# A change to a kernel

A Trainium2 kernel in Tile. Each change is traced through the code before it is run; then its result is given, and at the end why.

## The inputs

From the reference program:

~~~python
kernel_name = 'mk_prb_d2_jaxref_r4_6b225a'
~~~

The reference program's inputs, by name, type and shape:

~~~text
L0_attn_x: float32 [2, 2048, 256]
L0_attn_c_attn_w: float32 [256, 768]
L0_attn_c_attn_b: float32 [768]
L0_attn_c_proj_w: float32 [256, 256]
L0_attn_c_proj_b: float32 [256]
L0_ffn_ln_g: float32 [256]
L0_ffn_ln_b: float32 [256]
L0_ffn_abel_w: float32 [256, 256]
L0_ffn_abel_b: float32 [256]
L0_ffn_gate_w_moe: float32 [256, 8]
L0_ffn_gate_b_moe: float32 [8]
L0_ffn_w1: float32 [8, 256, 1024]
L0_ffn_b1: float32 [8, 1024]
L0_ffn_w2: float32 [8, 1024, 256]
L0_ffn_b2: float32 [8, 256]
L0_ffn_gens: float32 [3, 256, 256]
L0_ffn_mix_w: float32 [512, 1]
L0_ffn_mix_b: float32 [1]
L1_attn_in_proj_w: float32 [1024, 256]
L1_attn_conv_w: float32 [512, 1, 4]
L1_attn_conv_b: float32 [512]
L1_attn_x_proj_w: float32 [48, 512]
L1_attn_dt_proj_w: float32 [512, 16]
L1_attn_dt_proj_b: float32 [512]
L1_attn_A_log: float32 [512, 16]
L1_attn_D: float32 [512]
L1_attn_out_proj_w: float32 [256, 512]
L1_ffn_weight: float32 [256, 256]
L1_ffn_alpha: float32 [1]
L1_ffn_bias: float32 [256]
~~~

## The kernel

This version passes the check below. Parts that the changes do not touch are left out, as marked.

~~~python
import math
from contextlib import ExitStack
import numpy as np
import concourse.bass as bass
import concourse.tile as tile
from concourse import mybir
from concourse.masks import make_identity
from concourse._compat import with_exitstack
F32 = mybir.dt.float32
F32R = mybir.dt.float32r
AF = mybir.ActivationFunctionType
ALU = mybir.AluOpType
AX = mybir.AxisListType
PSUM = bass.MemoryType.PSUM
DRAM = bass.MemoryType.DRAM
P = 128
B = 2
S = 2048
D = 256
NT = B * S // P
TPB = S // P
CH = 512
H = 16
HS = 16
HP = P // 2
NG = 4
E = 8
DF = 1024
NF = DF // P
TOP = 2
SL = 256
MT = (TOP * B * S + E * (SL - 1)) // SL
FULL = TOP * B * S // SL + E // 2 + 1
KT = B * S // SL
DI = 512
NB = DI // P
DS = 16
DC = 4
DR = 16
EPS = 1e-5
BIG = 3.0e38
TERMS = 15
THETA = 2.0
FEW = 4
SQUARINGS = 18
NAN_NORM = 3.925724783138660 * 2.0**17
_COLS = {}
_ROWS = {}
def _place(table, sizes):
    at = 0
    for name, n in sizes:
        table[name] = (at, at + n)
        at += n
    return at
NCOLS = _place(
# ... lines 56 to 69 left out
NROWS = _place(
# ... lines 71 to 85 left out
def tile_model(ctx: ExitStack, tc: tile.TileContext, t, out):
    nc = tc.nc
    const = ctx.enter_context(tc.tile_pool(name="const", bufs=1))
    cols = const.tile([P, NCOLS], F32, name="cols")
    nc.scalar.dma_start(cols, t["cols"])
    rows = const.tile([P, NROWS], F32, name="rows")
    nc.scalar.dma_start(rows, t["rows"].partition_broadcast(P))
    def col(name):
        a, z = _COLS[name]
        return cols[:, a:z]
    def row(name):
        a, z = _ROWS[name]
        return rows[:, a:z]
    ident = const.tile([P, P], F32, name="ident")
    make_identity(nc, ident)
    ones = const.tile([P, P], F32, name="ones")
    nc.gpsimd.memset(ones, 1.0)
    rot = const.tile([P, 2, D], F32, name="rot")
    def rstd_of(pool, mv, n, name):
        r = pool.tile([P, n], F32, tag="rstd", name=name)
        nc.vector.tensor_scalar(r, mv[:, :, 1], EPS, None, ALU.add)
        nc.scalar.activation(r, r, AF.Sqrt)
        nc.vector.reciprocal(r, r)
        return r
    def stats_of(pool, src, n, name):
        st = pool.tile([P, n, 6], F32, tag="st", name=f"st_{name}")
        mv = pool.tile([P, n, 2], F32, tag="mv", name=f"mv_{name}")
        for i in range(n):
            nc.vector.bn_stats(st[:, i, :], src[:, i, :])
            nc.vector.bn_aggr(mv[:, i, :], st[:, i, :])
        return mv
    def normalised(pool, src, mv, r, n, tag, name):
        y = pool.tile([P, n, D], F32, tag=tag, name=name)
        for i in range(n):
            nc.vector.tensor_scalar(
                y[:, i, :], src[:, i, :], mv[:, i, 0:1], r[:, i : i + 1], ALU.subtract, ALU.mult
            )
        return y
    x_tiles = t["x"].rearrange("(n p) d -> p n d", p=P)
    out_tiles = out.rearrange("(n p) d -> p n d", p=P)
    QT = CH // P
    NCH = NT // QT
    keep = ctx.enter_context(tc.tile_pool(name="keep", bufs=1))
    scr = ctx.enter_context(tc.tile_pool(name="scr", bufs=1, space=DRAM))
    sab = keep.tile([P, NT], F32, name="sab")
    rw = keep.tile([P, 2], F32, name="rw")
    with ExitStack() as c0:
        xp = c0.enter_context(tc.tile_pool(name="xp", bufs=1))
        xa = xp.tile([P, NT, D], F32, name="xa")
        stage = c0.enter_context(tc.tile_pool(name="stage", bufs=2))
        xa_d = scr.tile([P, NT, D], F32, name="xa_d")
        n2_d = scr.tile([P, NT, D], F32, name="n2_d")
        ab_d = scr.tile([P, NT, D], F32, name="ab_d")
        x_d = scr.tile([MT * SL, D], F32, name="x_d")
        y_d = scr.tile([MT * SL, D], F32, name="y_d")
        qk_d = scr.tile([2, 2, D, B * S], F32, name="qk_d")
        with tc.tile_pool(name="vs", bufs=1) as vsp, tc.tile_pool(name="qk", bufs=3) as qk:
            stacks = {}
            v = vsp.tile([P, NT, H, HS + 1], F32, name="v")
            nc.gpsimd.memset(v[:, :, :, HS], 1.0)
            with tc.tile_pool(name="pa", bufs=2) as pa, tc.tile_pool(
                name="pa_w", bufs=1
            ) as pa_w, tc.tile_pool(name="pa_ps", bufs=3, space=PSUM) as pa_ps, tc.tile_pool(
                name="pa_pa", bufs=5, space=PSUM
            ) as pa_pa:
# ... lines 151 to 153 left out
                aw = pa_w.tile([P, 2, D + E], F32, name="aw")
                nc.sync.dma_start(aw[:, :, 0:D], t["abel_w"])
                nc.sync.dma_start(aw[:, :, D:], t["gate_w"])
                onesr = pa_w.tile([P, P], F32R, name="onesr_a")
                nc.vector.tensor_copy(onesr, ones)
                ba = parts_row(nc, pa_w, ident, (row("abel_b"), row("gate_b")), "ba")
                wv = pa_w.tile([P, 2, D], F32, name="wv")
                nc.sync.dma_start(wv, t["wv"])
                wd, bd = [], []
                for name in ("q", "k"):
                    ws = pa_w.tile([P, 2, NG, P], F32, tag="ws", name=f"w{name}")
                    nc.sync.dma_start(ws, t[f"w{name}"])
                    wt = pa_w.tile([P, 2, D], F32, name=f"w{name}d")
# ... lines 167 to 171 left out
                    bt = pa_w.tile([P, 2], F32, name=f"b{name}d")
# ... lines 173 to 181 left out
                zero = pa_w.tile([P, 1, D], F32, name="zero")
# ... lines 183 to 185 left out
                lg = keep.tile([P, NT, E], F32, name="lg")
                for c in range(NCH):
# ... lines 188 to 199 left out
                    x1 = pa.tile([P, 2, CH], F32, tag="x1", name=f"x1_{c}")
                    x2 = pa.tile([P, 2, CH], F32, tag="x2", name=f"x2_{c}")
                    for k in range(2):
                        p1 = pa_ps.tile([P, CH], F32, tag="tr", name=f"p1_{c}_{k}")
                        p2 = pa_ps.tile([P, CH], F32, tag="tr", name=f"p2_{c}_{k}")
# ... lines 205 to 218 left out
                    for i, name in enumerate(("q", "k")):
                        for m in range(2):
                            ps = pa_pa.tile([P, CH], F32, tag="ab", name=f"{name}_{c}_{m}")
# ... lines 222 to 229 left out
                            parts = pa.tile([P, 2, CH], F32R, tag="parts", bufs=3, name=f"{name}p_{c}_{m}")
# ... lines 231 to 242 left out
                    for h in range(2):
                        ps = pa_pa.tile([P, 2, D], F32, tag="ab", name=f"v_{c}_{h}")
# ... lines 245 to 261 left out
                    ab = pa.tile([P, QT, D], F32, tag="ab", name=f"ab_{c}")
                    for i in range(QT):
                        ps = pa_pa.tile([P, D + E], F32, tag="ab", name=f"abp_{c}_{i}")
# ... lines 265 to 275 left out
                    am = pa.tile([P, QT, D], F32, tag="am", name=f"am_{c}")
# ... lines 277 to 302 left out
def exponential(tc, t, g, row, ident, ones, pool, ps_pool, tag, out):
    nc = tc.nc
    shape = [P, 2, D]
    def sb(name):
        return pool.tile(shape, F32, tag=f"{name}{g}", bufs=1, name=f"{name}{g}")
    def product(lt, r, name):
        ps = ps_pool.tile(shape, F32, tag=tag, name=f"{name}_{g}")
        for m in range(2):
            for k in range(2):
                nc.tensor.matmul(
                    ps[:, m, :],
                    lhsT=lt[:, k, m * P : (m + 1) * P],
                    rhs=r[:, k, :],
                    start=(k == 0),
                    stop=(k == 1),
                )
        return ps
    def transposed(r, name):
        ps = ps_pool.tile(shape, F32, tag=tag, name=f"{name}_{g}")
        for m in range(2):
            for k in range(2):
                nc.tensor.transpose(
                    ps[:, k, m * P : (m + 1) * P], r[:, m, k * P : (k + 1) * P], ident
                )
        return ps
    a, at = sb("ga"), sb("gat")
# ... lines 329 to 333 left out
    ps = ps_pool.tile(shape, F32, tag=tag, name=f"nrm{g}")
    for k in range(2):
        nc.tensor.matmul(ps[:, 0, :], lhsT=ones, rhs=ab[:, k, :], start=(k == 0), stop=(k == 1))
    norm = pool.tile([P, 1], F32, bufs=1, name=f"norm{g}")
    nc.vector.tensor_reduce(norm, ps[:, 0, :], AX.X, ALU.max)
    on = pool.tile([P, SQUARINGS], F32, bufs=1, name=f"on{g}")
    nc.vector.tensor_scalar(on, row("thr"), norm, None, ALU.is_lt)
    off = pool.tile([P, SQUARINGS], F32, bufs=1, name=f"off{g}")
    nc.vector.tensor_scalar(off, on, -0.5, 1.0, ALU.mult, ALU.add)
    down = pool.tile([P, SQUARINGS], F32, bufs=1, name=f"down{g}")
    nc.vector.tensor_tensor_scan(down, off, off, 1.0, ALU.mult, ALU.bypass)
    scale = down[:, SQUARINGS - 1 : SQUARINGS]
    nc.vector.tensor_scalar(off, on, -1.0, 1.0, ALU.mult, ALU.add)
    fine = pool.tile([P, 2], F32, bufs=1, name=f"fine{g}")
# ... lines 348 to 384 left out
    def squarings(js):
        for j in js:
            nc.scalar.activation(was, r, AF.Copy, scale=off[:, j : j + 1])
            ps = product(rt, r, f"q{j}")
            nc.vector.scalar_tensor_tensor(r, ps, on[:, j : j + 1], was, ALU.mult, ALU.add)
            yield
            nc.scalar.copy(rt, transposed(r, f"rt{j}"))
            yield
    out[g] = (r, rt, on[:, FEW : FEW + 1], squarings)
def rotation(tc, t, row, ident, ones, pool, ps_pool, tag, rot, rw):
    nc = tc.nc
    done = {}
    def woven(going):
        while going:
            for x in list(going):
                if next(x, going) is going:
                    going.remove(x)
                else:
                    yield
    yield from woven([exponential(tc, t, g, row, ident, ones, pool, ps_pool, tag, done) for g in range(3)])
    many = pool.tile([P, 1], F32, name="many")
    nc.vector.tensor_tensor(many, done[0][2], done[1][2], ALU.add)
    nc.vector.tensor_tensor(many, many, done[2][2], ALU.add)
    count = pool.tile([P, 1], mybir.dt.int32, name="count")
# ... lines 409 to 414 left out
        for _ in woven([done[g][3](range(SQUARINGS - 1, FEW - 1, -1)) for g in range(3)]):
# ... lines 416 to 418 left out
    def product(lt, r, name):
        ps = ps_pool.tile([P, 2, D], F32, tag=tag, name=name)
        for m in range(2):
            for k in range(2):
                nc.tensor.matmul(
                    ps[:, m, :],
                    lhsT=lt[:, k, m * P : (m + 1) * P],
                    rhs=r[:, k, :],
                    start=(k == 0),
                    stop=(k == 1),
                )
        return ps
    ps = product(done[1][0], done[0][1], "left_ps")
    left = pool.tile([P, 2, D], F32, tag="g30", bufs=1, name="left")
# ... lines 433 to 436 left out
    turned = pool.tile([P, 2, D], F32, tag="g21", bufs=1, name="turned")
    nc.scalar.copy(turned, product(done[2][0], left, "turned_ps"))
    mw = pool.tile([P, 2], F32, bufs=1, name="mw")
# ... lines 440 to 442 left out
    ps = ps_pool.tile([P, 2], F32, tag=tag, name="rw_ps")
# ... lines 444 to 454 left out
def parts_row(nc, pool, ident, pieces, name, spare=None):
    n = sum(p.shape[-1] for p in pieces)
    pool_t, tags = spare or (pool, (f"{name}_hi", f"{name}_lo"))
    hi = pool_t.tile([P, n], F32R, tag=tags[0], name=f"{name}_hi")
    lo = pool_t.tile([P, n], F32, tag=tags[1], name=f"{name}_lo")
    at = 0
# ... lines 461 to 466 left out
    both = pool.tile([P, n], F32R, name=f"{name}_parts")
    nc.vector.scalar_tensor_tensor(both, hi.bitcast(F32), ident[:, 0:1], lo, ALU.mult, ALU.add)
    return both
def stages():
    return [(b, pr) for b in range(B) for pr in range(H // 2)]
def stacked(nc, pool, qk_d, s):
    b, pr = stages()[s]
    both = []
    for i, name in enumerate(("q", "k")):
        st = pool.tile([P, S], F32R, tag=name, name=f"{name}_{s}")
# ... lines 477 to 485 left out
def attention(tc, t, ident, ones, qk, qk_d, stacks, v, xa, router):
    nc = tc.nc
    NJ = S // CH
    QT = CH // P
    HC = CH // 2
    BF = mybir.dt.bfloat16
    LAG = 22
    with ExitStack() as ctx:
        w = ctx.enter_context(tc.tile_pool(name="at_w", bufs=1))
        vp = ctx.enter_context(tc.tile_pool(name="at_v", bufs=2))
        pp = ctx.enter_context(tc.tile_pool(name="at_p", bufs=4))
        sm = ctx.enter_context(tc.tile_pool(name="at_s", bufs=2))
        rt = ctx.enter_context(tc.tile_pool(name="rt", bufs=1))
        ps_s = ctx.enter_context(tc.tile_pool(name="at_ps", bufs=3, space=PSUM))
        ps_v = ctx.enter_context(tc.tile_pool(name="at_pv", bufs=1, space=PSUM))
        ps_m = ctx.enter_context(tc.tile_pool(name="at_pm", bufs=1, space=PSUM))
        wo = w.tile([P, 2, D], F32, name="wo")
# ... lines 503 to 508 left out
        mask = w.tile([P, P], F32, name="mask")
# ... lines 510 to 519 left out
        zeros = w.tile([P, P], BF, name="zeros")
        nc.gpsimd.memset(zeros, 0.0)
        pv = ps_v.tile([P, HC], F32, name="pv")
# ... lines 523 to 529 left out
        onesr = w.tile([P, P], F32R, name="onesr")
        nc.vector.tensor_copy(onesr, ones)
        places = []
        for i in range(2):
            pl = w.tile([P, P], F32, name=f"place{i}")
            nc.gpsimd.memset(pl, 0.0)
            places.append(pl)
        mine = w.tile([P, QT], F32, name="mine_q")
# ... lines 538 to 540 left out
        mine2 = w.tile([P, QT], F32, name="mine_q2")
# ... lines 542 to 548 left out
        def maxima(s):
            qT, kT = stacks[s]
            for j in range(NJ):
                u = f"{s}_{j}"
                best = sm.tile([P, QT, 2, NJ], F32, tag="best", name=f"best_{u}")
                for i in range(QT):
                    qs = slice(j * CH + i * P, j * CH + (i + 1) * P)
                    for c in range(j + 1):
                        n = CH if c < j else (i + 1) * P
                        ps = ps_s.tile([P, 2, CH], F32, tag="sc", name=f"m_{u}_{i}_{c}")
# ... lines 559 to 574 left out
                        if (i, c) == (QT - 1, j):
                            top = sm.tile([P, QT, 2], F32, tag="top", name=f"top_{u}")
# ... lines 577 to 579 left out
                            hi = sm.tile([P, QT, 2], F32R, tag="hi", name=f"hi_{u}")
# ... lines 581 to 587 left out
                            def turn(u=u, j=j):
                                pt = ps_m.tile([P, P], F32, tag="misc", name=f"mt_{u}")
                                nc.tensor.transpose(pt, places[j % 2], ident)
                                tp = tops[s, j] = sm.tile(
                                    [P, CH], F32R, tag="tops", bufs=5, name=f"tops_{u}"
                                )
                                for q in range(QT):
                                    nc.scalar.activation(
                                        tp[:, q * P : (q + 1) * P], pt, AF.Copy, scale=mine[:, q : q + 1]
                                    )
                            turns.insert(0, turn)
                        yield
        def attend(s, attn):
# ... lines 601 to 616 left out
            def finish(j, raw):
                u = f"{s}_{j}"
                tr = ps_m.tile([P, 2, 2, 2, 32], F32, tag="misc", name=f"tr_{u}")
# ... lines 620 to 623 left out
                inv = sm.tile([P, 2, 2, 2], F32, tag="inv", name=f"inv_{u}")
# ... lines 625 to 635 left out
            def leave(j):
                raw = sm.tile([P, HC], F32, tag="raw", name=f"raw_{s}_{j}")
                nc.scalar.copy(raw, pv)
                turns.append(lambda: finish(j, raw))
            for j in range(NJ):
                if pr == 0:
                    attn[j] = vp.tile([P, QT, D], F32, tag="attn", bufs=4, name=f"attn_{b}_{j}")
                tp = tops.pop((s, j))
                for kb in range(QT * (j + 1)):
                    off = max(0, kb - QT * j) * P
                    ps = ps_s.tile([P, 2, CH], F32, tag="sc", name=f"s_{s}_{j}_{kb}")
                    pt = pp.tile([P, 2, CH], F32, tag="pt", name=f"p_{s}_{j}_{kb}")
# ... lines 648 to 676 left out
        def output(b, j, attn):
            aT = sm.tile([P, 2, CH], F32, tag="aT", bufs=1, name=f"aT_{b}_{j}")
            for k in range(2):
                ps = ps_m.tile([P, CH], F32, tag="misc", name=f"aTp_{b}_{j}_{k}")
# ... lines 681 to 686 left out
            for c in range(2):
                po = ps_m.tile([P, 2, D], F32, tag="misc", name=f"po_{b}_{j}_{c}")
# ... lines 689 to 703 left out
        def first():
            for s in range(n_stages):
                if s + 1 < n_stages and s + 1 not in stacks:
                    stacks[s + 1] = stacked(nc, qk, qk_d, s + 1)
                yield from maxima(s)
        def second():
            for s in range(n_stages):
                yield from attend(s, attn)
        routing = router(rt, ps_m)
        n_units = n_stages * QT * NJ * (NJ + 1) // 2
        one, two = first(), second()
        tiles = (x for tick in range(n_units + LAG) for x in ((two,) if tick >= LAG else ()) + (one,))
        now = ()
        for at, x in enumerate(tiles):
# ... lines 718 to 742 left out
def route(tc, row, ones, lg, n2_d, x_d, keep, stage, gp, ps_m, out):
    nc = tc.nc
    full = [P, NT, E]
    wts = keep.tile([P, TOP, NT], F32, name="wts")
    slots = keep.tile([P, TOP, NT], mybir.dt.int32, name="slots")
    wrow = keep.tile([P, MT], mybir.dt.int32, name="wrow")
    who = keep.tile([P, MT], F32, name="who")
    used = keep.tile([P, 1], mybir.dt.int32, name="used")
    out.extend((lg, wts, slots, wrow, who, used))
    iota = row("iota").unsqueeze(1).to_broadcast(full)
    late = gp.tile([P, E], F32, name="late")
    nc.vector.tensor_scalar(late, row("iota"), float(E), None, ALU.add)
    late = late.unsqueeze(1).to_broadcast(full)
    tri = gp.tile([P, P], F32, name="tri")
# ... lines 757 to 766 left out
    pid = ps_m.tile([P, 1], F32, tag="misc", name="pid")
    nc.tensor.matmul(pid, lhsT=tri, rhs=ones[:, 0:1], start=True, stop=True)
    pid_sb = gp.tile([P, 1], F32, name="pid_sb")
    nc.scalar.copy(pid_sb, pid)
    yield
    tmp = gp.tile(full, F32, name="tmp")
    best, picks = [], []
    for i in range(TOP):
        m = gp.tile([P, NT], F32, name=f"best{i}")
# ... lines 776 to 781 left out
        at = gp.tile([P, NT], F32, name=f"at{i}")
        nc.vector.tensor_reduce(at, tmp, AX.X, ALU.min)
        yield
        pick = gp.tile(full, F32, name=f"pick{i}")
# ... lines 786 to 792 left out
    both = gp.tile(full, F32, name="both")
    nc.vector.tensor_tensor(both, picks[0], picks[1], ALU.add)
    yield
    sums = ps_m.tile([P, 2, NT, E], F32, tag="misc", name="sums")
# ... lines 797 to 804 left out
    sums_sb = gp.tile([P, 2, NT, E], F32, name="sums_sb")
# ... lines 806 to 809 left out
    upto = gp.tile([P, E, NT], F32, name="upto")
# ... lines 811 to 816 left out
    steps = gp.tile([P, KT], F32, name="steps")
# ... lines 818 to 821 left out
    over = gp.tile([P, E, KT], F32, name="over")
# ... lines 823 to 829 left out
    tiles = gp.tile([P, E], F32, name="tiles")
    nc.vector.tensor_reduce(tiles, over, AX.X, ALU.add)
    ends = gp.tile([P, E], F32, name="ends")
    nc.vector.tensor_tensor_scan(ends, ones[:, 0:E], tiles, 0.0, ALU.mult, ALU.add)
    nc.vector.tensor_copy(used, ends[:, E - 1 : E])
    base = gp.tile([P, E], F32, name="base")
# ... lines 836 to 838 left out
    place = gp.tile(full, F32, name="place")
# ... lines 840 to 845 left out
    for i in range(TOP):
        nc.vector.tensor_tensor(tmp, place, picks[i], ALU.mult)
        at = gp.tile([P, NT], F32, name=f"slot{i}")
# ... lines 849 to 853 left out
    def load(n):
        rows = stage.tile([P, D], F32, tag="rows", name=f"rows_{n}")
        nc.sync.dma_start(rows, n2_d[:, n, :])
        coming.append(rows)
# ... lines 858 to 875 left out
    for _ in rest:
        yield
def finish_route(tc, ones, gp, ends, pid_sb, best, wts, wrow, who):
    nc = tc.nc
    num = gp.tile([P, MT], F32, name="num")
    nc.vector.tensor_tensor_scan(num, ones[:, 0:MT], ones[:, 0:MT], 0.0, ALU.mult, ALU.add)
    past = gp.tile([P, MT, E - 1], F32, name="past")
# ... lines 883 to 890 left out
    wr = gp.tile([P, MT], F32, name="wr")
# ... lines 892 to 902 left out
def experts(tc, t, col, row, ident, ones, xa, xa_d, rot, rw, x_d, y_d, routes):
    nc = tc.nc
    wrow, who, used = routes[3:6]
    with ExitStack() as ctx:
        mp = ctx.enter_context(tc.tile_pool(name="mo", bufs=1))
# ... lines 908 to 910 left out
        b1s = mp.tile([P, MT, NF], F32, name="b1s")
        hot = mp.tile([P, MT, E], F32, name="hot")
# ... lines 913 to 918 left out
        b2 = mp.tile([P, D], F32, name="b2")
# ... lines 920 to 922 left out
        b2h = mp.tile([P, D], F32R, name="b2h")
        nc.vector.tensor_copy(b2h, b2)
        nc.vector.tensor_tensor(b2, b2, b2h.bitcast(F32), ALU.subtract)
        mine = mp.tile([P, 3, E], F32, name="mine")
# ... lines 927 to 929 left out
        half = mp.tile([P, 2], F32, name="half")
        nc.vector.tensor_reduce(half, mine[:, 0:2, :], AX.X, ALU.add)
        nc.vector.tensor_scalar(b2, b2, half[:, 1:2], None, ALU.mult)
        b2p = mp.tile([P, D], F32R, name="b2p")
        nc.vector.scalar_tensor_tensor(b2p, b2h.bitcast(F32), half[:, 0:1], b2, ALU.mult, ALU.add)
        b1 = col("b1").rearrange("p (e f) -> p f e", f=NF)
        part = mp.tile([P, MT, E], F32, name="part")
# ... lines 937 to 944 left out
        own = mp.tile([P, MT], F32, name="own")
        nc.vector.tensor_reduce(own, part, AX.X, ALU.add)
        ownr = mp.tile([P, MT], F32R, name="ownr")
        nc.vector.tensor_copy(ownr, own)
        none = mp.tile([P, D], F32, name="none")
# ... lines 950 to 952 left out
        with ExitStack() as c1:
            wp = c1.enter_context(tc.tile_pool(name="mo_w", bufs=3))
            hp = c1.enter_context(tc.tile_pool(name="mo_h", bufs=2))
            ps_x = c1.enter_context(tc.tile_pool(name="mo_px", bufs=2, space=PSUM))
            ps_h = c1.enter_context(tc.tile_pool(name="mo_ph", bufs=3, space=PSUM))
            ps_o = c1.enter_context(tc.tile_pool(name="mo_po", bufs=2, space=PSUM))
            ps_e = c1.enter_context(tc.tile_pool(name="mo_pe", bufs=1, space=PSUM))
            ep = c1.enter_context(tc.tile_pool(name="mo_e", bufs=1))
# ... lines 961 to 963 left out
            def expert_tile(i):
                w1 = wp.tile([P, 2 * DF], F32, tag="w1", name=f"w1_{i}")
                w2 = wp.tile([P, NF * D], F32, tag="w2", name=f"w2_{i}")
# ... lines 967 to 973 left out
                xg = hp.tile([P, 2, D], F32, tag="xg", name=f"xg_{i}")
# ... lines 975 to 977 left out
                px = ps_x.tile([P, 2, SL], F32, tag="x", name=f"px_{i}")
# ... lines 979 to 983 left out
                xT = hp.tile([P, 2, SL], F32, tag="xT", name=f"xT_{i}")
# ... lines 985 to 993 left out
                hT = hp.tile([P, NF, SL], F32, tag="hT", name=f"hT_{i}")
                for f in range(NF):
                    ph = ps_h.tile([P, SL], F32, tag="h", name=f"h_{i}_{f}")
# ... lines 997 to 1007 left out
                po = ps_o.tile([P, 2, D], F32, tag="o", name=f"o_{i}")
# ... lines 1009 to 1024 left out
                yt = hp.tile([P, 2, D], F32, tag="yt", name=f"yt_{i}")
# ... lines 1026 to 1037 left out
def mix_and_state_space(tc, t, col, row, ident, ones, rot, routes, sab, rw, y_d, ab_d, xa_d, out_tiles):
    nc = tc.nc
    NC = S // CH
    QT = CH // P
    NU = NB * DS // 4
    C4 = P // 4
    full = [P, NB, CH]
    with ExitStack() as ctx:
        w = ctx.enter_context(tc.tile_pool(name="ss_w", bufs=1))
        one = ctx.enter_context(tc.tile_pool(name="ss_1", bufs=1))
        two = ctx.enter_context(tc.tile_pool(name="ss_2", bufs=2))
        bcp = ctx.enter_context(tc.tile_pool(name="ss_bc", bufs=4))
        wk = ctx.enter_context(tc.tile_pool(name="ss_k", bufs=1))
        xcp = ctx.enter_context(tc.tile_pool(name="ss_x", bufs=4))
        dr = ctx.enter_context(tc.tile_pool(name="ss_d", bufs=2, space=DRAM))
        ps_y = ctx.enter_context(tc.tile_pool(name="ss_py", bufs=1, space=PSUM))
        ps_u = ctx.enter_context(tc.tile_pool(name="ss_pu", bufs=1, space=PSUM))
        ps_m = ctx.enter_context(tc.tile_pool(name="ss_pm", bufs=2, space=PSUM))
        w_in = w.tile([P, 2, 2 * DI], F32, name="w_in")
        nc.sync.dma_start(w_in, t["in_proj"])
        w_x = w.tile([P, NB, DR + 2 * DS], F32, name="w_x")
        for to, fr in ((0, 0), (DR, DR + DS), (DR + DS, DR)):
            nc.sync.dma_start(w_x[:, :, to : to + DS], t["x_proj"][:, :, fr : fr + DS])
        w_dt = w.tile([DR + 2 * DS, DI], F32, name="w_dt")
# ... lines 1062 to 1066 left out
        w_out = w.tile([P, NB, D], F32, name="w_out")
        nc.sync.dma_start(w_out, t["out_proj"])
        a_neg = w.tile([P, 4, NU], F32, name="a_neg")
# ... lines 1070 to 1078 left out
        sel = w.tile([P, C4], F32, name="sel")
        nc.vector.tensor_reduce(sel, ident.rearrange("p (r c) -> p c r", r=4), AX.X, ALU.add)
        decay = [w.tile(full, F32, name=f"decay{i}") for i in range(2)]
        for x in decay:
            nc.gpsimd.memset(x[:, :, 0:1], 0.0)
        dmat = w.tile([P, NB, P], F32, name="dmat")
        for m in range(NB):
            nc.vector.tensor_scalar(dmat[:, m, :], ident, col("d")[:, m : m + 1], None, ALU.mult)
        taps = w.tile([P, NB * DC, P], F32, name="taps")
# ... lines 1088 to 1090 left out
        onesr = w.tile([P, P], F32R, name="onesr_s")
        nc.vector.tensor_copy(onesr, ones)
        bp = parts_row(nc, w, ident, (row("bias"),), "bias", (one, ("k", "xr")))
        nmb = w.tile([P, 1], F32, name="nmb")
        nc.vector.tensor_scalar(nmb, row("mix_b"), -1.0, None, ALU.mult)
        eps = w.tile([P, 1], F32, name="eps")
        nc.gpsimd.memset(eps, EPS)
        wt = one.tile([P, 2, D], F32, tag="k", name="wt")
        nc.sync.dma_start(wt, t["weight"])
        tern = w.tile([P, 2, D], F32, name="tern")
        nc.scalar.activation(tern, wt, AF.Abs)
        part = w.tile([P, 1], F32, name="part")
        nc.vector.tensor_reduce(part, tern, AX.XY, ALU.add)
        ps = ps_m.tile([P, 1], F32, tag="mm", name="absum")
        nc.tensor.matmul(ps, lhsT=ones, rhs=part, start=True, stop=True)
        lim = w.tile([P, 2], F32, name="lim")
# ... lines 1107 to 1113 left out
        for b in range(B):
            cr = w.tile([P, NU, 4], F32, name=f"carry{b}")
            nc.gpsimd.memset(cr, 0.0)
            carry.append(cr)
            tl = w.tile([P, NB, DC - 1], F32, name=f"tail{b}")
            nc.gpsimd.memset(tl, 0.0)
            tail.append(tl)
        held = []
        def settle(n=0):
            while len(held) > n:
                take, ps = held.pop(0)
                take(ps)
        def mm(name, shape=(P, CH)):
            settle(1)
            return ps_m.tile(list(shape), F32, tag="mm", name=name)
        def issued(ps, take):
            settle(0)
            held.append((take, ps))
        def project(m, xnT, name):
            ps = mm(name)
            for k in range(2):
                nc.tensor.matmul(
                    ps,
                    lhsT=w_in[:, k, m * P : (m + 1) * P],
                    rhs=xnT[:, k, :],
                    start=(k == 0),
                    stop=(k == 1),
                )
            return ps
        def mix(at):
# ... lines 1144 to 1146 left out
            ys = one.tile([P, TOP, QT, D], F32, tag="ys", name=f"ys_{u}")
# ... lines 1148 to 1164 left out
            ab = one.tile([P, QT, D], F32, tag="k", name=f"ab_{u}")
            nc.sync.dma_start(ab, ab_d[:, n0 : n0 + QT, :])
            xc = m_["xc"] = xcp.tile([P, QT, D], F32, tag="xc", name=f"xc_{u}")
# ... lines 1168 to 1190 left out
            g = one.tile([P, 2, QT], F32, tag="g", bufs=2, name=f"g_{u}")
            def sigmoid(ps):
                nc.scalar.activation(g[:, 0, :], ps, AF.Exp, scale=-1.0, bias=nmb)
                nc.scalar.activation(g[:, 1, :], g[:, 0, :], AF.Identity, bias=1.0)
                nc.vector.reciprocal(g[:, 0, :], g[:, 1, :])
                nc.scalar.activation(g[:, 1, :], g[:, 0, :], AF.Identity, scale=-1.0, bias=1.0)
# ... lines 1197 to 1207 left out
                def add(ps, h=h):
                    for i in range(2):
                        n = 2 * h + i
                        nc.vector.scalar_tensor_tensor(
                            xc[:, n, :], ps[:, i, :], g[:, 0, n : n + 1], xc[:, n, :], ALU.mult, ALU.add
                        )
# ... lines 1214 to 1221 left out
            mv = one.tile([P, QT, 2], F32, tag="mv", bufs=2, name=f"mv3_{u}")
            st = one.tile([P, QT, 6], F32, tag="st", bufs=2, name=f"st3_{u}")
# ... lines 1224 to 1227 left out
            r = one.tile([P, 2, QT], F32, tag="r", bufs=3, name=f"r3_{u}")
# ... lines 1229 to 1231 left out
            nm = one.tile([P, QT], F32, tag="nm", bufs=3, name=f"nm3_{u}")
            nc.gpsimd.tensor_tensor(nm, mv[:, :, 0], r[:, 1, :], ALU.mult)
            yield
            n3 = one.tile([P, QT, D], F32, tag="k", name=f"n3_{u}")
# ... lines 1236 to 1240 left out
            xnT = m_["xnT"] = two.tile([P, 2, CH], F32, tag="xnT", bufs=3, name=f"xnT_{u}")
# ... lines 1242 to 1251 left out
        def ahead(at):
# ... lines 1253 to 1256 left out
            xr = one.tile([P, NB, CH + DC - 1], F32, tag="xr", name=f"xr_{u}")
# ... lines 1258 to 1266 left out
            xs = m_["xs"] = two.tile(full, F32, tag="xs", name=f"xs_{u}")
            for m in range(NB):
# ... lines 1269 to 1277 left out
                issued(
                    ps,
                    lambda ps, m=m: nc.scalar.activation(
                        xs[:, m, :], ps, AF.Identity, bias=col("conv_b")[:, m : m + 1]
                    ),
                )
                yield
            settle()
            nc.scalar.activation(xs, xs, AF.Silu)
            yield
            ps = mm(f"xp_{u}", (DR + 2 * DS, CH))
            for m in range(NB):
                nc.tensor.matmul(
                    ps, lhsT=w_x[:, m, :], rhs=xs[:, m, :], start=(m == 0), stop=(m == NB - 1)
                )
            xp = m_["xp"] = two.tile([DR + 2 * DS, CH], F32, tag="xp", name=f"xp_sb_{u}")
            c_d = m_["c_d"] = dr.tile([DS, CH], F32, tag="c_d", name=f"c_d_{u}")
            def out_of(ps):
                nc.scalar.copy(xp, ps)
                nc.sync.dma_start(c_d, xp[DR : DR + DS, :])
            issued(ps, out_of)
            yield
            settle()
            dt = one.tile(full, F32, tag="dt", name=f"dt_{u}")
            for m in range(NB):
                ps = mm(f"dt_{u}_{m}")
                nc.tensor.matmul(
                    ps, lhsT=w_dt[0:DR, m * P : (m + 1) * P], rhs=xp[0:DR, :], start=True, stop=True
                )
                issued(
                    ps,
                    lambda ps, m=m: nc.scalar.activation(
                        dt[:, m, :], ps, AF.Identity, bias=col("dt_b")[:, m : m + 1]
                    ),
                )
                yield
            settle()
            s1 = one.tile(full, F32, tag="xr", name=f"s1_{u}")
            nc.scalar.activation(s1, dt, AF.Abs)
            yield
            nc.scalar.activation(s1, s1, AF.Exp, scale=-1.0)
            yield
            nc.vector.scalar_tensor_tensor(dt, dt, 0.0, s1, ALU.max, ALU.add)
            yield
            nc.scalar.activation(s1, s1, AF.Identity, bias=1.0)
            yield
            nc.vector.scalar_tensor_tensor(dt, s1, 1.0, dt, ALU.subtract, ALU.subtract)
            yield
            nc.scalar.activation(s1, s1, AF.Ln)
            yield
            dd_d = m_["dd_d"] = dr.tile([NB, C4, 2, 4, CH], F32, tag="dd_d", name=f"dd_d_{u}")
            def spill(i, x):
                for q in range(4):
                    nc.sync.dma_start(
                        dd_d[:, :, i, q, :].rearrange("m h c -> h m c"), x[C4 * q : C4 * (q + 1), :, :]
                    )
            nc.gpsimd.tensor_tensor(dt, s1, dt, ALU.subtract)
            spill(0, dt)
            yield
            nc.gpsimd.tensor_tensor(s1, dt, xs, ALU.mult)
            spill(1, s1)
            yield
        def gated(at, ms):
            m_ = of[at]
            nc.gpsimd.tensor_tensor(m_["zs"][:, ms, :], m_["xs"][:, ms, :], m_["zs"][:, ms, :], ALU.mult)
        def leave(at):
            (c, b), m_ = units[at], of[at]
            n0 = (b * NC + c) * QT
            xnT, zs, xc = m_["xnT"], m_["zs"], m_["xc"]
            for h in range(2):
                ps = mm(f"out_{b}_{c}_{h}", (P, 2, D))
                for i in range(2):
                    ts = slice((2 * h + i) * P, (2 * h + i + 1) * P)
                    for k in range(2):
                        nc.tensor.matmul(
                            ps[:, i, :], lhsT=xnT[:, k, ts], rhs=tern[:, k, :], start=(k == 0), stop=False
                        )
                    nc.tensor.matmul(ps[:, i, :], lhsT=onesr, rhs=bp, start=False, stop=False)
                    for m in range(NB):
                        nc.tensor.matmul(
# ... lines 1358 to 1371 left out
        def behind(at):
# ... lines 1373 to 1386 left out
            zs = m_["zs"] = one.tile(full, F32, tag="zs", name=f"zs_{b}_{c}")
            for m in range(NB):
                issued(
                    project(NB + m, m_["xnT"], f"z_{b}_{c}_{m}"),
                    lambda ps, m=m: nc.scalar.copy(zs[:, m, :], ps),
                )
                yield
            settle()
            nc.scalar.activation(zs, zs, AF.Silu)
            yield
        units = [(c, b) for c in range(NC) for b in range(B)]
        of = [{} for _ in units]
        places = {}
        kinds = (
            [(0, 2), (1, 1), (2, 0), (2, 3), (3, 2), (4, 0), (5, 0), (5, 2), (6, 0), (6, 2)]
            + [(7, 0), (7, 2), (8, 1), (8, 2), (9, 1), (9, 2), (10, 0), (11, 0)],
# ... lines 1403 to 1408 left out
        for kind, where in enumerate(kinds):
            for p in where:
                places.setdefault(p, []).append(kind)
        def spread(at, m):
            dd = two.tile([P, 2, 4, CH], F32, tag="dd", name=f"dd_{at}_{m}")
            for r in range(4):
                nc.sync.dma_start(dd[C4 * r : C4 * (r + 1)], of[at]["dd_d"][m])
            of[at]["dd", m] = dd
        def c_rows(at, g):
            cc = bcp.tile([P, 1, CH], F32, tag="cc", name=f"cc_{at}_{g}")
            for r in range(4):
                nc.sync.dma_start(
                    cc[C4 * r : C4 * (r + 1), 0, :], of[at]["c_d"][4 * g + r].partition_broadcast(C4)
                )
            of[at]["cc", g] = cc
        def first(at, m):
            m_ = of[at]
            a0 = one.tile([P, 4, 4], F32, tag="a0", bufs=2, name=f"a0_{at}_{m}")
            nc.gpsimd.tensor_tensor(
                a0,
                a_neg[:, :, 4 * m : 4 * m + 4].rearrange("p q g -> p g q"),
                m_["dd", m][:, 0, :, 0].unsqueeze(1).to_broadcast([P, 4, 4]),
                ALU.mult,
            )
            yield
            nc.scalar.activation(a0, a0, AF.Exp)
            yield
            c0 = one.tile([P, 4, 4], F32, tag="c0", bufs=2, name=f"c0_{at}_{m}")
            nc.gpsimd.tensor_tensor(c0, a0, carry[units[at][1]][:, 4 * m : 4 * m + 4, :], ALU.mult)
            m_["c0", m] = c0
            yield
        NG = len(units) * NU
        def decays(G, q):
            if G < NG:
                at, n = divmod(G, NU)
                nc.scalar.activation(
                    decay[G % 2][:, q, 1:],
                    of[at]["dd", n // 4][:, 0, q, 1:],
                    AF.Exp,
                    scale=a_neg[:, q, n : n + 1],
                )
        def spread_b(G):
            if G < NG:
                at, n = divmod(G, NU)
                bb = of[at]["bb", n] = ps_u.tile([P, 1, CH], F32, tag="bb", name=f"bb_{at}_{n}")
                nc.tensor.matmul(
                    bb[:, 0, :],
                    lhsT=w_dt[DR + DS :, (n % 4) * P : (n % 4 + 1) * P],
                    rhs=of[at]["xp"][DR + DS :, :],
                    start=True,
                    stop=True,
                )
        def product(G):
            if G < NG:
                at, n = divmod(G, NU)
                uh = of[at]["uh", n] = ps_u.tile(full, F32, tag="uh", name=f"uh_{at}_{n}")
                nc.vector.tensor_tensor(
                    uh, of[at]["dd", n // 4][:, 1], of[at]["bb", n].to_broadcast(full), ALU.mult
                )
        def summed(G):
# ... lines 1469 to 1473 left out
            if g == 0:
                of[at]["y"] = ps_y.tile([P, CH], F32, tag="y", name=f"y_{at}_{m}")
                nc.tensor.matmul(
                    of[at]["y"], lhsT=dmat[:, m, :], rhs=of[at]["xs"][:, m, :], start=True, stop=False
                )
            for q in range(4):
                nc.tensor.matmul(
                    of[at]["y"][C4 * q : C4 * (q + 1), :],
                    lhsT=sel,
                    rhs=hh[:, q, :],
                    start=False,
                    stop=(g == 3),
                    tile_position=(0, C4 * q),
                )
        def taken(G):
            if G >= 0 and G % 4 == 3:
                at, n = divmod(G, NU)
                nc.scalar.copy(of[at]["xs"][:, n // 4, :], of[at]["y"])
        ctx.enter_context(tc.manual_schedule())
        mixes = [mix(at) for at in range(len(units))]
        aheads = [ahead(at) for at in range(len(units))]
        for _ in mixes[0]:
            pass
        for _ in aheads[0]:
            next(mixes[1], None)
        for _ in mixes[1]:
            pass
        spread(0, 0)
        for g in range(4):
            c_rows(0, g)
        for _ in range(CH // P * TOP + TOP):
            next(mixes[2], None)
        for _ in range(NB):
            next(aheads[1], None)
        for _ in first(0, 0):
            pass
        for q in range(4):
            decays(0, q)
# ... lines 1512 to 1514 left out
        def steps(at, n, q):
            for kind in places.get((n, q), ()):
                next(flows[kind], None)
        starts = nothing
        for G in range(NG):
            at, n = divmod(G, NU)
            (c, b), m_ = units[at], of[at]
            m, g = divmod(n, 4)
            more = at + 1 < len(units)
            if n == 0:
                flows = [
                    aheads[at + 1] if more else nothing,
                    behind(at),
                    mixes[at + 2] if at + 2 < len(units) else nothing,
                    mixes[at + 3] if at + 3 < len(units) else nothing,
                    aheads[at + 2] if at + 2 < len(units) else nothing,
                ]
            if g == 0 and m + 1 < NB:
                spread(at, m + 1)
            if more and n == 12:
                spread(at + 1, 0)
            if more and m == NB - 1:
                c_rows(at + 1, g)
            if g == 2:
                starts = first(at, m + 1) if m + 1 < NB else first(at + 1, 0) if more else nothing
            spread_b(G + 1)
            for q in range(2):
                decays(G + 1, q)
            if g >= 2:
                next(starts, None)
            steps(at, n, 0)
            uh = m_["uh", n]
            nc.vector.tensor_tensor(uh[:, :, 0], uh[:, :, 0], m_["c0", m][:, g, :], ALU.add)
            hh = m_["hh", n] = wk.tile(full, F32, tag="hh", bufs=3, name=f"hh_{at}_{n}")
            nc.vector.tensor_tensor_scan(
# ... lines 1550 to 1576 left out
        for _ in leave(len(units) - 1):
            pass
def _blocks(a):
    k, m = a.shape
    return np.ascontiguousarray(a.reshape(k // P, P, m).transpose(1, 0, 2))
def _columns(v):
    return np.ascontiguousarray(v.reshape(-1, P).T)
def _layout(i):
# ... lines 1585 to 1587 left out
    qkv, qkv_b = f["L0_attn_c_attn_w"], f["L0_attn_c_attn_b"]
    def spread(w):
        o = np.zeros((w.shape[0], NG, NG, 32), dt)
        o[..., :HS] = w.reshape(-1, NG, NG, HS)
        return o.reshape(-1, NG * P)
# ... lines 1593 to 1638 left out
def kernel(**inputs):
# ... lines 1640 to 1643 left out
    t = {
        n: nc.dram_tensor(f"in_{n}", a.shape, mybir.dt.from_np(a.dtype), kind="ExternalInput").ap()
        for n, a in arrays.items()
    }
    out = nc.dram_tensor("out_x", (B * S, D), F32, kind="ExternalOutput").ap()
# ... lines 1649 to 1653 left out
~~~

## The check

Each version is built for the chip and then run in the instruction-level simulator with its race detector on. The run must end, and the outputs must be finite and agree with the reference within bounds. A version can fail by a data race, a semaphore race, a deadlock, NaN or inf, wrong values, a read of memory that it has not written, or a refusal by the build. The simulator fills memory that was never written with NaN and refuses most reads of bytes that still belong to an earlier tile. Tile gives a tile its slot at its first write; tiles of one tag take their slots in the order in which the code first writes them, while other ready work may be reordered; a deadlock over slots is found when the kernel is built.

## Change 1, to the kernel above

~~~diff
--- before.py
+++ after.py
@@ -1299,7 +1299,42 @@
             yield
             settle()
             dt = one.tile(full, F32, tag="dt", name=f"dt_{u}")
-            for m in range(NB):
+            if at == 0:
+                s0 = one.tile([P, CH], F32, tag="xr", name="s0")
+                v = dt[:, 0, :]
+                ps = mm("dt_0")
+                nc.tensor.matmul(ps, lhsT=w_dt[0:DR, 0:P], rhs=xp[0:DR, :], start=True, stop=True)
+                nc.scalar.activation(v, ps, AF.Identity, bias=col("dt_b")[:, 0:1])
+                nc.scalar.activation(s0, v, AF.Abs)
+                nc.scalar.activation(s0, s0, AF.Exp, scale=-1.0)
+                nc.vector.scalar_tensor_tensor(v, v, 0.0, s0, ALU.max, ALU.add)
+                nc.scalar.activation(s0, s0, AF.Identity, bias=1.0)
+                nc.vector.scalar_tensor_tensor(v, s0, 1.0, v, ALU.subtract, ALU.subtract)
+                nc.scalar.activation(s0, s0, AF.Ln)
+                nc.vector.tensor_tensor(v, s0, v, ALU.subtract)
+                nc.vector.tensor_tensor(s0, v, xs[:, 0, :], ALU.mult)
+                yield
+                settle()
+                dd = m_["dd", 0] = two.tile([P, 2, 4, CH], F32, tag="dd", name="dd_0_0")
+                over = one.tile([P, 4, P], F32, tag="zs", name="over")
+                for q in range(4):
+                    nc.vector.tensor_copy(
+                        over[:, q, :].rearrange("p (r c) -> p r c", r=4),
+                        ident[:, C4 * q : C4 * (q + 1)].unsqueeze(1).to_broadcast([P, 4, C4]),
+                    )
+                for q in range(4):
+                    for i, x in enumerate((v, s0)):
+                        ps = mm(f"over_{q}_{i}")
+                        nc.tensor.matmul(ps, lhsT=over[:, q, :], rhs=x, start=True, stop=True)
+                        issued(
+                            ps,
+                            lambda ps, q=q, i=i: (nc.vector.tensor_copy if i else nc.scalar.copy)(
+                                dd[:, i, q, :], ps
+                            ),
+                        )
+                settle()
+                yield
+            for m in range(1 if at == 0 else 0, NB):
                 ps = mm(f"dt_{u}_{m}")
                 nc.tensor.matmul(
                     ps, lhsT=w_dt[0:DR, m * P : (m + 1) * P], rhs=xp[0:DR, :], start=True, stop=True
@@ -1313,6 +1348,8 @@
                 yield
             settle()
             s1 = one.tile(full, F32, tag="xr", name=f"s1_{u}")
+            if at == 0:
+                s1, dt, xs = s1[:, 1:], dt[:, 1:], xs[:, 1:]
             nc.scalar.activation(s1, dt, AF.Abs)
             yield
             nc.scalar.activation(s1, s1, AF.Exp, scale=-1.0)
@@ -1329,7 +1366,8 @@
             def spill(i, x):
                 for q in range(4):
                     nc.sync.dma_start(
-                        dd_d[:, :, i, q, :].rearrange("m h c -> h m c"), x[C4 * q : C4 * (q + 1), :, :]
+                        dd_d[NB - x.shape[1] :, :, i, q, :].rearrange("m h c -> h m c"),
+                        x[C4 * q : C4 * (q + 1), :, :],
                     )
             nc.gpsimd.tensor_tensor(dt, s1, dt, ALU.subtract)
             spill(0, dt)
@@ -1406,9 +1444,22 @@
             [(n, q) for n in range(8, 12) for q in (0, 2)] + [(12, 3), (13, 3)],
             [(14, 1), (14, 3), (15, 1), (15, 3)],
         )
-        for kind, where in enumerate(kinds):
-            for p in where:
-                places.setdefault(p, []).append(kind)
+        kinds0 = (
+            [(3, 0), (3, 1), (3, 2), (3, 3), (4, 0), (4, 2), (5, 0), (5, 2), (6, 0), (6, 2), (7, 0)]
+            + [(7, 1), (7, 2), (7, 3), (8, 0), (8, 2), (9, 1), (9, 2), (10, 1), (10, 2), (11, 0), (12, 0)],
+            kinds[1],
+            [(6, 2), (7, 0), (7, 2), (8, 0), (9, 0), (9, 2), (10, 0), (10, 3), (11, 1), (11, 2)]
+            + [(12, 2), (12, 3), (13, 1), (13, 3)],
+            [(n, q) for n in range(10, 14) for q in (1, 3)] + [(14, 2), (15, 0)],
+            kinds[4],
+            [(n, q) for n in range(2, 6) for q in (0, 2)] + [(5, 3), (6, 1)],
+            [(0, 0)] * 3 + [(0, 1)] * 5 + [(0, 2), (0, 2), (0, 3)],
+            [(1, 0), (1, 1), (1, 2), (1, 3), (2, 0), (2, 1), (2, 1), (2, 2), (2, 2), (2, 3)],
+        )
+        for first_chunk, ks in ((True, kinds0), (False, kinds)):
+            for kind, where in enumerate(ks):
+                for n, q in where:
+                    places.setdefault((first_chunk, n, q), []).append(kind)
         def spread(at, m):
             dd = two.tile([P, 2, 4, CH], F32, tag="dd", name=f"dd_{at}_{m}")
             for r in range(4):
@@ -1494,17 +1545,15 @@
         aheads = [ahead(at) for at in range(len(units))]
         for _ in mixes[0]:
             pass
-        for _ in aheads[0]:
-            next(mixes[1], None)
-        for _ in mixes[1]:
-            pass
-        spread(0, 0)
+        for _ in range(2 * NB + 2):
+            next(aheads[0])
+            next(mixes[1])
+        next(aheads[0])
         for g in range(4):
             c_rows(0, g)
-        for _ in range(CH // P * TOP + TOP):
-            next(mixes[2], None)
-        for _ in range(NB):
-            next(aheads[1], None)
+        for _ in range(4):
+            next(mixes[1])
+        next(aheads[0])
         for _ in first(0, 0):
             pass
         for q in range(4):
@@ -1513,7 +1562,7 @@
         product(0)
         nothing = iter(())
         def steps(at, n, q):
-            for kind in places.get((n, q), ()):
+            for kind in places.get((at == 0, n, q), ()):
                 next(flows[kind], None)
         starts = nothing
         for G in range(NG):
@@ -1529,9 +1578,11 @@
                     mixes[at + 3] if at + 3 < len(units) else nothing,
                     aheads[at + 2] if at + 2 < len(units) else nothing,
                 ]
-            if g == 0 and m + 1 < NB:
+                if at == 0:
+                    flows += [mixes[2], aheads[0], mixes[1]]
+            if n == (1 if G < 4 else 4 * m) and m + 1 < NB:
                 spread(at, m + 1)
-            if more and n == 12:
+            if more and n == (12 if at else 13):
                 spread(at + 1, 0)
             if more and m == NB - 1:
                 c_rows(at + 1, g)
~~~

### Trace

1. Hunks in order.
 - a: `ahead` gains an `at == 0` block. It touches `s0` (pool `one`, tag `xr`), `dt[:, 0]`, PSUM tag `mm`, `dd_0_0` (tag `dd`) and `over` (tag `zs`). The `dt` loop starts at 1 for unit 0.
 - b: `s1, dt, xs` become `[:, 1:]` views for unit 0.
 - c: `spill` writes `dd_d[NB - x.shape[1] :]`.
 - d: `kinds0` is added, and `places` is keyed by `(first_chunk, n, q)`.
 - e: the prologue is shortened, and `spread(0, 0)` is removed.
 - f: `steps` uses the new key.
 - g: `flows` gains three entries for unit 0, and the `spread` conditions change.

2. How many steps does `ahead` have? The printed yields are conv 4, Silu 1, xp 1, dt 4 and tail 8 (Abs, Exp, max-add, Identity, subtract, Ln, two spills), which makes 18. The old schedule spent 4 in the prologue and 10 + 8 = 18 in `kinds[0]`, so 22 in total, leaving 4 in the hidden projection part. Ten `next(aheads[0])` (2*4+2) therefore stop just after `issued(ps, out_of)`. The eleventh runs `settle()`, which writes `xp` and issues the store to `c_d`, then the new column-0 work. `c_rows(0, g)` comes after it, so `c_d` has a writer before its first reader.

3. Is the column-0 arithmetic that of the old path? `v` = x + bias and `s0` = exp(-|v|). Then `v` = max(v,0)+s0, `s0` = 1+e, `v` = (s0-1)-v, `s0` = ln(s0) and `v` = s0-v. This matches operation for operation, with the last subtract and the product moved to Vector. `xs[:, 0, :]` was settled and passed through Silu at the ninth step. `mm("dt_0")` is consumed directly. `held` is empty there, so the two `mm` slots suffice.

4. Does the matmul replace the DRAM round trip correctly? The old one gave `dd[32r+h, i, q, c]` = x_i[32q+h, 0, c]. The new `over[p, q, 32r+h]` is ident[p, 32q+h], so `over[:, q, :]`.T @ x places row 32q+h at partition 32r+h. For q=0, output partition 33 takes row 1. For q=3, partition 127 takes row 127. i=0 is `v` (dt) and i=1 is `s0` (dt*xs), the same order as `spill(0, dt)` and `spill(1, s1)`. The four groups of 32 columns fill all of `over`. The operands are fp32, K=128, N=512: exactly one bank, as the Trainium skill's PSUM page allows per matmul. The copies out run on Scalar and Vector, both able to read PSUM, in 4-byte data. Each product adds x*1 and zeros, which is harmless with finite x.

5. Late-bound closures: could `dd`, `dt` or `xs` change under a held lambda? The over loop passes `q=q, i=i`, holds at most one entry, and `settle()` follows it. The dt lambdas name `dt`, but `settle()` stands before `s1, dt, xs = ...`, so columns 1 to 3 go to the full tile. `m_["xs"]` keeps the full tile.

6. Slots of tag `xr` (one buffer): xr_0, then `s0`, then s1_0, then xr_1. `s0` is last read by the over_3_1 matmul, issued before the twelfth step ends. s1_0 is first written in G=0. xr_1 comes with aheads[1] at (3,0), after the spills of G=0. Tag `zs`: `over` is first written in the prologue, while `behind(0)` only starts in the loop. Both new tiles are smaller than their tag's largest, so there is no space growth. Tag `dt`: dt_1 is written from about (7,1), long after the unit 0 spills.

7. Unit 0's remaining steps: three of dt and eight of tail are eleven. `kinds0[6]` has 3 + 5 + 3 = 11. By hand, (0,0) does m=1,2,3. (0,1) does Abs through the second subtract. (0,2) does Ln, then allocates `dd_d` and runs spill 0. (0,3) does spill 1. `x.shape[1]` is 3, so `dd_d[1:]` receives `[32, 3, CH]`, equal shapes. For later units it is 4, giving `dd_d[0:]`.
 `spread(0, 1)` is at n=1, after that. For G>=4 in unit 0 the condition is n=4 or 8 (n=12 is stopped by `m + 1 < NB`). For later units it is n=0, 4, 8. No read of `dd_d[0]` for unit 0 remains, since `spread(0, 0)` is gone and `dd_0_0` is written on chip before `first(0, 0)`. The DRAM store-then-load order is the completion wait Tile inserts between DMAs on the same tile. Queue order is not relied on.

8. Does dd_0_1 come in time? `first(0, 1)` is made at G=2 and `decays(4)` at G=3, both after G=1. dd_0_2 at G=4 reuses dd_0_0's slot. `decays` and `product` run ahead of their own G, so reads of dd_0_0 are already in the program. No cycle appears there.

9. Unit 1 ahead: `kinds0[0]` has 11 + 11 = 22 entries, ending at (12,0). `spread(1, 0)` moved to n=13. `c_rows(1, g)` starts at n=12, while `out_of` is settled by the eleventh entry, (7,0). aheads[1] needs `xnT` of mixes[1].
 mixes[1] gets 10 + 4 = 14 prologue steps and ten in `kinds0[7]`, ending at (2,3), before (3,0). mixes[2] gets 10 + 14 = 24, the same total, which fits a mix of 24 yields. `kinds[2]` is left out, so this agreement is support rather than proof.

10. Could two mixes collide in one-buffer tags `ys` and `k`? mixes[2] starts at (2,0), when mixes[1] has made 14 + 4 = 18 steps. By (2,3) mixes[2] has made only two. The constant `CH // P * TOP + TOP` suggests eight single gathers first, so `ab` in tag `k` comes no sooner than that. mixes[3] starts at (10,1), with mixes[2] at 17 steps. Its eighth is at (13,3), where kind 2 is stepped before kind 3 and mixes[2] makes its last. The ninth, at (14,2), follows. The `k` slot is then free. Whether `ys` is fully read by step 17 depends on left-out lines of `mix`. The printed order puts `xc`, gate, add, statistics, n3 and xnT after it, and the last seven steps plausibly cover only that tail.

11. Do shared `held` entries go wrong when generators interleave differently? Every `mm` does `settle(1)` and every `issued` does `settle(0)`, so at most one result waits, whichever generator made it. mixes[0] runs alone, so mix itself needs nobody else's settle.

12. Names: `flows` has eight entries for unit 0, matching `kinds0`, and five later. mixes[3] receives its ten early steps, aheads[2] its four through `kinds[4]`. The new loop over `n, q` only binds locals that are reassigned before use.

13. Weighing: no printed line gives a certain fault. The largest remaining risk is a slot cycle on `ys` under the manual schedule, which is possible only through unseen lines of `mix`. The riskiest new access is Vector, Scalar and `first(0, 0)` reading `dd_0_0`. It is closed by the over loop, which writes all eight `[:, i, q, :]` slices, and the `settle()` behind it. The forecast is a pass.

Verdict before the run: it passes the check (chance of passing: 82 in 100).

### Result

The version passed the check. It also gave the right result on a Trainium2 chip.

## Why change 1 passed

A near version produced NaN or inf:

~~~text
NonfiniteError: c_d_0_0_17819 has 16384 nan elements, 100%
~~~

From that version to this one:

~~~diff
--- before.py
+++ after.py
@@ -1549,7 +1549,7 @@
             next(aheads[0])
             next(mixes[1])
+        next(aheads[0])
         for g in range(4):
             c_rows(0, g)
-        next(aheads[0])
         for _ in range(4):
             next(mixes[1])
~~~

`c_rows(0, g)` in the shortened prologue is the easiest place to break. It reads `of[at]["c_d"]`, which is written only by `out_of`, through `nc.sync.dma_start(c_d, xp[DR : DR + DS, :])`. The tenth `next(aheads[0])` stops just after `issued(ps, out_of)`. The name `c_d` then exists, but the store is only held. The added eleventh `next(aheads[0])` opens with `settle()`, which issues the copy to `xp` and the store before the four `c_rows` calls.

The near version made that step after the `c_rows` loop. Its loads were traced before the store, so no dependency could put the store first. The message fits: `c_d_0_0` has 16384 NaN elements, 100%. That is 32 * 512, one row of `c_d` read through `partition_broadcast(C4)`. It also shows that no step of `mixes[1]` flushed the held entry first.

The rule comes from the checker's description: never-written memory holds NaN. The code supplies the order, since Tile derives dependencies from accesses as they are traced.

In unit 0, column 0 no longer goes through DRAM; later units still spill it. The loop named `over_{q}_{i}` writes all eight slices of `dd_0_0`, and `settle()` completes its issue before `first(0, 0)`. The eleven entries of `kinds0[6]` finish the spills of columns 1 to 3 at (0,3), before `spread(0, 1)` at n=1.

The trace in hindsight. The forecast was right. Step 2 decided it: it placed the eleventh step's `settle()` before `c_rows`, which is exactly what the near version lacks. Steps 4, 7 and 8 close the on-chip spread and the later loads. The recounts hold: 18 printed yields, 22 entries, 11 remaining steps, and 24 steps for `mixes[1]`.

Step 13 ranked `dd_0_0` as the riskiest new access, although the run shows `c_d` to be as delicate. The four hidden projection yields in step 2, the 24-yield length in step 9 and the `ys` and `k` lifetimes in step 10 rested on left-out lines. The pass settles the doubt about a slot cycle, and the chip run confirms the values.

To carry over. When generator steps are reordered and writes are deferred in a list such as `held`, count `next` calls up to the one whose `settle()` issues the write, and check that it precedes the first read; an existing tile name does not show that its write was issued.
